# A change to a kernel

A Trainium2 kernel in Tile for eight cores. Each change is traced through the code before it is run; then its result is given, and at the end why.

## The inputs

From the reference program:

~~~python
kernel_name = 'mk_sandwich_d1_jaxref_r8_631e5f'
~~~

The reference program's inputs, by name, type and shape, before any split over the cores:

~~~text
L0_attn_x: bfloat16 [4, 512, 256]
L0_attn_Wq1: bfloat16 [256, 128]
L0_attn_Wq2: bfloat16 [128, 512]
L0_attn_Wk1: bfloat16 [256, 128]
L0_attn_Wk2: bfloat16 [128, 512]
L0_attn_Wv: bfloat16 [256, 512]
L0_attn_Wo: bfloat16 [512, 256]
L0_attn_norm_w: bfloat16 [512]
L0_ffn_W1: bfloat16 [6, 1024, 256]
L0_ffn_B1: bfloat16 [6, 1024]
L0_ffn_W2: bfloat16 [6, 256, 1024]
L0_ffn_B2: bfloat16 [6, 256]
L0_ffn_LN_G: bfloat16 [5, 256]
L0_ffn_LN_B: bfloat16 [5, 256]
~~~

## The kernel

This version passes the check below.

~~~python
import numpy as np
import concourse.bass as bass
from concourse import mybir
from concourse.masks import make_identity
AF = mybir.ActivationFunctionType
ALU = mybir.AluOpType
BF = mybir.dt.bfloat16
F32 = mybir.dt.float32
CORES = ("core_a", "core_b", "hbm")
HALO = 64
NT = HALO + 256
D = 256
NB = 6
def input_shard_spec():
    return {
        "L0_attn_x": (("core_a", "core_b"), None, None),
        "L0_ffn_W1": (None, CORES, None),
        "L0_ffn_W2": (None, None, CORES),
        "L0_ffn_B1": (None, CORES),
    }
PW = 512
SH = 0.5
def kernel(tc, ins, outs):
    nc = tc.nc
    groups = [list(range(8))]
    x = ins["L0_attn_x"]
    out = outs[0]
    mask_src = nc.inline_tensor(
        np.concatenate([np.zeros((128, 1)), np.ones((128, 1))]).astype(np.float32), name="halo_mask")
    with (
        tc.sbuf_pool(name="const", bufs=1) as cp,
        tc.sbuf_pool(name="work", bufs=2) as wp,
        tc.psum_pool(name="ps", bufs=2) as pp,
    ):
        def ph(name="h"):
            return pp.tile([128, 512], F32, tag="h", name=name, bufs=4)
        def py(name="y"):
            return pp.tile([128, 512], F32, tag="y", name=name)
        def pt(dtype=F32, name="t"):
            return pp.tile([128, 512 if dtype == F32 else 1024], dtype, tag="t", name=name)
        half = nc.sync.partition_id() % 2
        x_sb = cp.tile([128, 2, D], BF, name="x_sb")
        x_h = cp.tile([128, D], BF, name="x_h")
        mask = cp.tile([128, 1], F32, name="mask")
        w1s = cp.tile([128, NB, D], BF, name="w1s")
        w2s = cp.tile([128, 2, NB, 128], BF, name="w2s")
        wk1 = cp.tile([128, 2, 128], BF, name="wk1")
        wq1 = cp.tile([128, 2, 128], BF, name="wq1")
        wk2 = cp.tile([128, 512], BF, name="wk2")
        wq2 = cp.tile([128, 512], BF, name="wq2")
        wv = cp.tile([128, 2, 512], BF, name="wv")
        wo = cp.tile([128, 4, D], BF, name="wo")
        prm = cp.tile([32, 128], BF, name="prm")
        gbc = cp.tile([128, 5 * D], BF, name="gbc")
        brow = cp.tile([128, NB * D], BF, name="brow")
        hlf = cp.tile([128, 1], F32, name="hlf")
        warm = cp.tile([128, 1], F32, name="warm")
        nc.vector.memset(hlf[:], 0.5)
        nc.vector.memset(prm[:], 0.0)
        nc.vector.memset(brow[:].bitcast(F32), 0.0)
        nc.vector.memset(brow[64:65, 0:D], 1.0)
        lnb, lng = ins["L0_ffn_LN_B"].rearrange("(o n) d -> o (n d)", o=1), ins["L0_ffn_LN_G"].rearrange("(o n) d -> o (n d)", o=1)
        nc.gpsimd.dma_start(out=brow[0:1, :], in_=ins["L0_ffn_B2"].rearrange("(o n) d -> o (n d)", o=1))
        nc.gpsimd.dma_start(out=brow[32:33, D:], in_=lnb)
        nc.gpsimd.dma_start(out=brow[64:65, D:], in_=lng)
        nc.sync.dma_start(out=x_sb[:], in_=x[0, bass.ds(half * 256, 256), :].rearrange("(t p) d -> p t d", p=128))
        nc.sync.dma_start(out=x_h[0:HALO, :], in_=x[0, bass.ds(half * (256 - HALO), HALO), :])
        nc.sync.dma_start(out=mask[:], in_=mask_src[bass.ds(half * 128, 128), :])
        nc.scalar.dma_start(out=wk1[:], in_=ins["L0_attn_Wk1"].rearrange("(c p) m -> p c m", p=128))
        nc.scalar.dma_start(out=prm[0:6, :], in_=ins["L0_ffn_B1"][:, :])
        nc.scalar.dma_start(out=prm[6:16, :], in_=ins["L0_ffn_LN_G"].rearrange("n (r p) -> (n r) p", p=128))
        nc.scalar.dma_start(out=prm[16:20, :], in_=ins["L0_attn_norm_w"].rearrange("(r p) -> r p", p=128))
        nc.scalar.dma_start(out=wk2[:], in_=ins["L0_attn_Wk2"][:, :])
        nc.scalar.dma_start(out=wq1[:], in_=ins["L0_attn_Wq1"].rearrange("(c p) m -> p c m", p=128))
        nc.scalar.activation(warm[:], hlf[:], AF.Sigmoid)
        nc.sync.dma_start(out=wv[:], in_=ins["L0_attn_Wv"].rearrange("(c p) m -> p c m", p=128))
        nc.sync.dma_start(out=wq2[:], in_=ins["L0_attn_Wq2"][:, :])
        nc.sync.dma_start(out=w1s[:], in_=ins["L0_ffn_W1"].rearrange("n h d -> h n d"))
        nc.sync.dma_start(out=gbc[:], in_=lng.partition_broadcast(128))
        nc.sync.dma_start(out=wo[:], in_=ins["L0_attn_Wo"].rearrange("(c p) m -> p c m", p=128))
        for c in range(2):
            nc.sync.dma_start(out=w2s[:, c], in_=ins["L0_ffn_W2"][:, c * 128:(c + 1) * 128, :].rearrange("n d h -> d n h"))
        ident = cp.tile([128, 128], BF, name="ident")
        make_identity(nc, ident[:])
        nhalf = cp.tile([128, 1], F32, name="nhalf")
        nc.gpsimd.memset(nhalf[:], -0.5)
        mv3 = [cp.tile([128, 2], F32, name=f"mv3_{j}") for j in range(3)]
        bmg = cp.tile([128, NB, D], BF, name="bmg")
        rbc = cp.tile([128, NB, D], F32, name="rbc")
        selb = cp.tile([128, 128], BF, name="selb")
        nc.gpsimd.memset(selb[:], 0.0)
        nc.gpsimd.memset(selb[32:33, :], 1.0 / SH)
        nc.gpsimd.memset(selb[64:65, :], -1.0)
        ones2 = cp.tile([128, 128], BF, name="ones2")
        nc.gpsimd.memset(ones2[:], 0.0)
        nc.gpsimd.memset(ones2[0:1, :], 1.0)
        nc.gpsimd.memset(ones2[32:33, :], 1.0)
        nc.gpsimd.memset(ones2[64:65, :], -SH)
        stats = []
        for k in range(4):
            st = cp.tile([128, 9], F32, name=f"st{k}")
            nc.gpsimd.memset(st[:, 6:8], 0.0)
            nc.gpsimd.memset(st[:, 8:9], 256 * 1e-5)
            stats.append(st)
        scount = [0]
        def rpow(v):
            r = wp.tile([128, 1], F32, name="rstd", bufs=4)
            nc.gpsimd.tensor_tensor(r[:], v, nhalf[:], op=ALU.pow)
            return r
        def stats_of(src, rows=128, eps=True, mv=None):
            st = stats[scount[0] % 4]
            scount[0] += 1
            if mv is None:
                mv = wp.tile([128, 2], F32, name="mv", bufs=4)[:]
            nc.vector.bn_stats(st[0:rows, 0:6], src)
            nc.vector.bn_aggr(mv[0:rows], st[0:rows, 0:9 if eps else 6])
            return mv
        def normed(src):
            mv = stats_of(src)
            r = rpow(mv[:, 1:2])
            xc = wp.tile([128, D], BF, name="xc", bufs=3)
            nc.vector.tensor_scalar(xc[:], src, mv[:, 0:1], None, op0=ALU.subtract)
            xn = wp.tile([128, D], BF, name="xn", bufs=3)
            nc.vector.tensor_scalar(xn[:], xc[:], r[:], SH, op0=ALU.mult, op1=ALU.add)
            return xn
        def transposed(xn, rows=128):
            p = pt(BF, name="xTp")
            for c in range(2):
                nc.tensor.transpose(p[:, c * 128:c * 128 + rows], xn[0:rows, c * 128:(c + 1) * 128], ident[0:rows, 0:rows])
            return p
        pc = cp.tile([128, 32], F32, name="pc")
        b1c = cp.tile([128, 6], F32, name="b1c")
        negw = cp.tile([128, 4], F32, name="negw")
        wos = cp.tile([128, 4, D], BF, name="wos")
        def params():
            p = pt(BF, name="pT")
            nc.tensor.transpose(p[:, 0:32], prm[:], ident[0:32, 0:32])
            nc.vector.tensor_copy(pc[:], p[:, 0:32])
            nc.vector.tensor_scalar(negw[:], pc[:, 16:20], -1.0, None, op0=ALU.mult)
            nc.vector.tensor_scalar(b1c[:], pc[:, 0:6], 1.0 / (SH * 256), None, op0=ALU.mult)
        mineT = cp.tile([128, NB, PW], BF, name="mineT")
        pieces = [(i, 1) for i in range(NB)]
        every = [cp.tile([128, 8, n * PW], BF, name=f"every{i}") for i, n in pieces]
        wg = cp.tile([128, NB - 1, D], BF, name="wg")
        wn = cp.tile([128, NB, D], BF, name="wn")
        cadd = cp.tile([128, NB], F32, name="cadd")
        def spread(dst, sel, k):
            p = pt(name="spread")
            nc.tensor.matmul(p[:], sel[:], brow[:, k * 512:(k + 1) * 512], start=True, stop=True)
            nc.scalar.copy(dst[:, 2 * k:2 * k + 2, :].rearrange("p n d -> p (n d)"), p[:])
        def gain(i):
            nc.gpsimd.tensor_tensor(wg[:, i - 1, :], w1s[:, i, :], gbc[:, (i - 1) * D:i * D], op=ALU.mult)
        def rowsum(i):
            junk = wp.tile([128, D], BF, name="junkb")
            nc.vector.tensor_tensor_reduce(junk[:], w1s[:, i, :], bmg[:, i, :], op0=ALU.mult, op1=ALU.add,
                                           scale=1.0 / 256, scalar=b1c[:, i:i + 1], accum_out=cadd[:, i:i + 1])
        def shift(i):
            src = w1s[:, 0, :] if i == 0 else wg[:, i - 1, :]
            if i < 2:
                nc.vector.tensor_scalar(wn[:, i, :], src, cadd[:, i:i + 1], None, op0=ALU.add)
            else:
                nc.scalar.activation(wn[:, i, :], src, AF.Identity, bias=cadd[:, i:i + 1])
        def turn(i, cp_eng=None):
            p = pt(BF, name="wT")
            for c in range(2):
                nc.tensor.transpose(p[:, c * 128:(c + 1) * 128], wn[:, i, c * 128:(c + 1) * 128], ident[:])
            for c in range(2):
                nc.tensor.transpose(p[:, 256 + c * 128:256 + (c + 1) * 128], w2s[:, c, i, :], ident[:])
            (cp_eng or nc.scalar.copy)(mineT[:, i, :], p[:, 0:512])
        def send(cc, k):
            s, n = pieces[k]
            cc.remote_dma_broadcast_einops(
                every[k][:], mineT[:, s:s + n, :].rearrange("p n f -> p (n f)"), remote_sem=cc.sems[k],
                repeat="R p f -> S p R f")
        xnT = cp.tile([128, 2, NT], BF, name="xnT")
        k1T = cp.tile([128, NT], BF, name="k1T")
        q1T = cp.tile([128, 256], BF, name="q1T")
        def prelude():
            w = ph(name="warmup")
            for c in range(16):
                nc.tensor.matmul(w[:, 0:128], ident[:], ident[:], start=True, stop=True)
            spread(bmg, selb, 0)
            tiles = [(x_sb[:, 0], 128, HALO), (x_sb[:, 1], 128, HALO + 128), (x_h, HALO, 0)]
            r3 = [cp.tile([128, 1], F32, name=f"r3_{j}") for j in range(3)]
            def bnst(j):
                nc.vector.bn_stats(stats[j][0:tiles[j][1], 0:6], tiles[j][0][0:tiles[j][1], :])
            def bnag(j):
                rows = tiles[j][1]
                nc.vector.bn_aggr(mv3[j][0:rows], stats[j][0:rows])
                nc.gpsimd.tensor_tensor(r3[j][0:rows], mv3[j][0:rows, 1:2], nhalf[0:rows], op=ALU.pow)
            bnst(0)
            bnst(1)
            bnag(0)
            bnst(2)
            bnag(1)
            bnag(2)
            ps = []
            for j, (src, rows, col) in enumerate(tiles):
                xn = wp.tile([128, D], BF, name="xn0", bufs=3)
                if j == 2:
                    nc.vector.tensor_tensor(r3[j][0:rows], r3[j][0:rows], mask[0:rows], op=ALU.mult)
                nc.vector.tensor_scalar(xn[0:rows], src[0:rows, :], mv3[j][0:rows, 0:1], r3[j][0:rows],
                                        op0=ALU.subtract, op1=ALU.mult)
                p = transposed(xn, rows)
                nc.scalar.copy(xnT[:, :, col:col + rows], p[:, 0:256].rearrange("p (c t) -> p c t", c=2)[:, :, 0:rows])
            params()
            spread(bmg, selb, 1)
            rowsum(0)
            shift(0)
            rowsum(1)
            p = py(name="k1p")
            for c in range(2):
                nc.tensor.matmul(p[:, 0:NT], wk1[:, c], xnT[:, c, :], start=c == 0, stop=c == 1)
            nc.scalar.copy(k1T[:], p[:, 0:NT])
            p = py(name="q1p")
            for c in range(2):
                nc.tensor.matmul(p[:, 0:256], wq1[:, c], xnT[:, c, HALO:NT], start=c == 0, stop=c == 1)
            att_k(0)
            att_k(1)
            nc.vector.tensor_copy(q1T[:], p[:, 0:256])
            att_v(0)
            att_qm(0)
        oT = cp.tile([128, 4, 256], BF, name="oT")
        ac = [{} for _ in range(4)]
        def att_v(c):
            cs = slice(c * 128, (c + 1) * 128)
            ac[c]["vp"] = ph(name="vp")
            for e in range(2):
                nc.tensor.matmul(ac[c]["vp"][:, 0:NT], wv[:, e, cs], xnT[:, e, :], start=e == 0, stop=e == 1)
        def att_k(c):
            cs = slice(c * 128, (c + 1) * 128)
            t = ac[c]
            for n in ("f", "a", "kv"):
                t[n] = wp.tile([128, NT], F32, name=n)
            t["h"] = wp.tile([128, NT], BF, name="hscan")
            t["q"] = wp.tile([128, 256], BF, name="q")
            t["sq"] = wp.tile([128, 256], BF, name="sq")
            t["ql"] = wp.tile([128, 256], BF, name="ql")
            ac[c]["kp"] = ph(name="kp")
            nc.tensor.matmul(ac[c]["kp"][:, 0:NT], wk2[:, cs], k1T[:], start=True, stop=True)
        def att_qm(c):
            t = ac[c]
            cs = slice(c * 128, (c + 1) * 128)
            t["qp"] = py(name="qp")
            nc.tensor.matmul(t["qp"][:, 0:256], wq2[:, cs], q1T[:], start=True, stop=True)
        def att_f(c):
            nc.scalar.activation(ac[c]["f"][:], ac[c]["kp"][:, 0:NT], AF.Sigmoid)
        def att_a(c):
            nc.scalar.activation(ac[c]["a"][:], ac[c]["f"][:], AF.Sigmoid)
        def att_q(c):
            nc.scalar.activation(ac[c]["sq"][:], ac[c]["qp"][:, 0:256], AF.Sigmoid)
            nc.scalar.copy(ac[c]["ql"][:], ac[c]["qp"][:, 0:256])
            nc.gpsimd.tensor_tensor(ac[c]["q"][:], ac[c]["sq"][:], ac[c]["ql"][:], op=ALU.mult)
        def att_kv(c):
            nc.vector.scalar_tensor_tensor(ac[c]["kv"][:], ac[c]["a"][:], 1.0, ac[c]["vp"][:, 0:NT],
                                           op0=ALU.subtract, op1=ALU.mult)
        def att_scan(c):
            nc.vector.tensor_tensor_scan(ac[c]["h"][:], ac[c]["a"][:], ac[c]["kv"][:], 0.0, op0=ALU.mult, op1=ALU.add)
        def att_o(c):
            eng = nc.vector if c % 2 else nc.gpsimd
            eng.tensor_tensor(oT[:, c, :], ac[c]["q"][:], ac[c]["h"][:, HALO:NT], op=ALU.mult)
        def fold_wo(c):
            nc.scalar.mul(wos[:, c], wo[:, c], negw[:, c:c + 1])
        x1 = [None, None]
        xT = [None, None]
        def to_xT(j, xn):
            p = transposed(xn)
            t = wp.tile([128, 2, 128], BF, name="xT", bufs=4)
            nc.vector.tensor_copy(t[:].rearrange("p c t -> p (c t)"), p[:, 0:256])
            xT[j] = t
        ypre = [None, None]
        def residual(j, u, i):
            res = wp.tile([128, D], BF, name="res", bufs=3)
            if i == 0:
                nc.gpsimd.tensor_tensor(res[:], u[:], rbc[:, 0, :], op=ALU.add)
            else:
                t = wp.tile([128, D], F32, name="ug")
                nc.gpsimd.tensor_tensor(t[:], u[:], gbc[:, (i - 1) * D:i * D], op=ALU.mult)
                nc.gpsimd.tensor_tensor(res[:], t[:], rbc[:, i, :], op=ALU.add)
            ypre[j] = res
        def attn_mm():
            gps = [(pt(name="gram"), py(name="att")) for _ in range(2)]
            for cs in ((0, 1, 2), (3,)):
                for j, (g, p) in enumerate(gps):
                    js = slice(j * 128, (j + 1) * 128)
                    for c in cs:
                        nc.tensor.matmul(p[:, 0:256], oT[:, c, js], wos[:, c], start=c == 0, stop=c == 3)
                    for c in cs:
                        nc.tensor.matmul(g[:, 0:128], oT[:, c, js], oT[:, c, js], start=c == 0, stop=c == 3)
            return gps
        def attn_out(gps):
            mvs, rs, zs, xcs, xns = [], [], [], [], []
            for g, p in gps:
                mv = wp.tile([128, 2], F32, name="mv", bufs=4)
                nc.vector.bn_stats(stats[2][:, 0:6], p[:, 0:256])
                junk = wp.tile([128, 128], F32, name="junk")
                ms = wp.tile([128, 1], F32, name="ms")
                nc.vector.tensor_tensor_reduce(junk[:], g[:, 0:128], ident[:], op0=ALU.mult, op1=ALU.add,
                                               scale=1.0, scalar=512e-6, accum_out=ms[:])
                nc.vector.bn_aggr(mv[:], stats[2][:, 0:6])
                v2 = wp.tile([128, 1], F32, name="v2")
                nc.vector.scalar_tensor_tensor(v2[:], ms[:], 1e-5 / 512, mv[:, 1:2], op0=ALU.mult, op1=ALU.add)
                rs.append(rpow(v2[:]))
                mvs.append(mv)
            def zsub(j):
                zt = wp.tile([128, D], F32, name="z")
                nc.vector.tensor_scalar(zt[:], gps[j][1][:, 0:256], mvs[j][:, 0:1], None, op0=ALU.subtract)
                zs.append(zt)
            def resid(j):
                x1[j] = cp.tile([128, D], F32, name=f"x1_{j}")
                nc.vector.scalar_tensor_tensor(x1[j][:], zs[j][:], rs[j][:], x_sb[:, j], op0=ALU.mult, op1=ALU.add)
            def bnst(j):
                mvs[j] = wp.tile([128, 2], F32, name="mv", bufs=4)
                nc.vector.bn_stats(stats[j][:, 0:6], x1[j][:])
            def bnag(j):
                nc.vector.bn_aggr(mvs[j][:], stats[j][:])
                rs[j] = rpow(mvs[j][:, 1:2])
            def cent(j):
                xc = wp.tile([128, D], BF, name="xc", bufs=3)
                nc.vector.tensor_scalar(xc[:], x1[j][:], mvs[j][:, 0:1], None, op0=ALU.subtract)
                xcs.append(xc)
            def scal(j):
                xn = wp.tile([128, D], BF, name="xn", bufs=3)
                nc.vector.tensor_scalar(xn[:], xcs[j][:], rs[j][:], SH, op0=ALU.mult, op1=ALU.add)
                xns.append(xn)
            zsub(0)
            resid(0)
            zsub(1)
            bnst(0)
            resid(1)
            bnag(0)
            bnst(1)
            cent(0)
            bnag(1)
            scal(0)
            cent(1)
            scal(1)
            to_xT(0, xns[0])
            to_xT(1, xns[1])
            residual(0, xns[0], 0)
            residual(1, xns[1], 0)
            scount[0] = 2
        o_mine = cp.tile([128, 2, D], BF, name="o_mine")
        o_all = [cp.tile([128, 8, D], BF, name=f"o_all{j}") for j in range(2)]
        def final(j, y):
            mv = stats_of(y[:, 0:256])
            r = rpow(mv[:, 1:2])
            z = wp.tile([128, D], F32, name="z")
            nc.vector.tensor_scalar(z[:], y[:, 0:256], mv[:, 0:1], None, op0=ALU.subtract)
            nc.vector.scalar_tensor_tensor(o_mine[:, j], z[:], r[:], x1[j][:], op0=ALU.mult, op1=ALU.add)
        warm2 = cp.tile([128, 1], F32, name="warm2")
        E = mybir.EngineType
        ENG = {E.PE, E.Activation, E.DVE, E.Pool}
        with tc.collective(replica_groups=groups, shared_outs=[e[:] for e in every], sems=NB) as cc:
            with tc.manual_schedule(engines=ENG):
                prelude()
                gain(1)
                att_f(0)
                att_f(1)
                att_a(0)
                att_a(1)
                att_q(0)
                att_v(1)
                att_qm(1)
                att_kv(0)
                att_scan(0)
                shift(1)
                att_o(0)
                att_kv(1)
                att_scan(1)
                att_q(1)
                att_o(1)
                att_k(2)
                att_f(2)
                att_k(3)
                att_f(3)
                att_v(2)
                att_qm(2)
                att_a(2)
                att_a(3)
                att_v(3)
                att_qm(3)
                att_q(2)
                att_q(3)
                att_kv(2)
                att_scan(2)
                att_kv(3)
                att_o(2)
                att_scan(3)
                att_o(3)
                turn(0)
                send(cc, 0)
                for c in range(4):
                    fold_wo(c)
                turn(1)
                send(cc, 1)
                gain(2)
                gain(3)
                spread(bmg, selb, 2)
                nc.scalar.activation(warm2[:], hlf[:], AF.Gelu)
                rowsum(2)
                hot = ph(name="hot")
                for c in range(12):
                    nc.tensor.matmul(hot[:, 0:128], ident[:], ident[:], start=True, stop=True)
                gps = attn_mm()
                for k in range(3):
                    spread(rbc, ones2, k)
                hot = ph(name="hot")
                for c in range(50):
                    nc.tensor.matmul(hot[:, 0:128], ident[:], ident[:], start=True, stop=True)
                attn_out(gps)
                pend = None
                shift(2)
                gain(4)
                gain(5)
                for i in range(3, NB):
                    rowsum(i)
                    shift(i)
                for s in range(2 * NB):
                    i, j = s // 2, s % 2
                    if j == 0:
                        cc.wait_inc(cc.sems[i], 16, acquire=[every[i][:]])
                    w = every[i]
                    t = xT[j]
                    hT = wp.tile([128, 8, 128], BF, name="hT")
                    for b in range(2):
                        hp = ph(name="hp")
                        for r in range(4):
                            for c in range(2):
                                nc.tensor.matmul(hp[:, r * 128:(r + 1) * 128], w[:, b * 4 + r, c * 128:(c + 1) * 128], t[:, c],
                                                 start=c == 0, stop=c == 1)
                        for r in range(0, 4, 2):
                            nc.scalar.activation(hT[:, b * 4 + r:b * 4 + r + 2].rearrange("p r t -> p (r t)"),
                                                 hp[:, r * 128:(r + 2) * 128], AF.Gelu)
                    y = py(name="yf")
                    nc.tensor.matmul(y[:, 0:256], ident[:], ypre[j][:], start=True, stop=False)
                    for r in range(8):
                        nc.tensor.matmul(y[:, 0:256], hT[:, r], w[:, r, 256:512], start=False, stop=r == 7)
                        if r == 2 and pend is not None:
                            to_xT(1 - j, pend)
                            pend = None
                        if r == 4 and s == 0:
                            turn(2)
                    if s in (1, 2, 3):
                        turn(2 + s)
                    if i < NB - 1:
                        pend = normed(y[:, 0:256])
                        residual(j, pend, i + 1)
                    else:
                        final(j, y)
                    if s in (0, 2, 3, 4):
                        send(cc, {0: 2, 2: 3, 3: 4, 4: 5}[s])
        with tc.collective(replica_groups=groups, shared_outs=[o[:] for o in o_all], sems=2) as cc:
            for j in range(2):
                cc.remote_dma_broadcast_einops(o_all[j][:], o_mine[:, j], remote_sem=cc.sems[j], repeat="R p f -> S p R f")
            for j in range(2):
                cc.wait_inc(cc.sems[j], 16, acquire=[o_all[j][:]])
        ov = out.rearrange("b (h t p) d -> t p (b h) d", t=2, p=128)
        for j in range(2):
            nc.sync.dma_start(out=ov[j], in_=o_all[j][:])
~~~

## The check

Each version is built for the chip and then run in the instruction-level simulator with its race detector on. The run must end, and the outputs must be finite and agree with the reference within bounds. A version can fail by a data race, a semaphore race, a deadlock, NaN or inf, wrong values, a read of memory that it has not written, or a refusal by the build. The simulator fills memory that was never written with NaN and refuses most reads of bytes that still belong to an earlier tile. Tile gives a tile its slot at its first write; tiles of one tag take their slots in the order in which the code first writes them, while other ready work may be reordered; a deadlock over slots is found when the kernel is built.

## Change 1, to the kernel above

~~~diff
--- before.py
+++ after.py
@@ -86,21 +86,22 @@
         nc.gpsimd.memset(nhalf[:], -0.5)
         mv3 = [cp.tile([128, 2], F32, name=f"mv3_{j}") for j in range(3)]
         bmg = cp.tile([128, NB, D], BF, name="bmg")
+        nc.vector.memset(bmg[:, 0, :], -1.0)
         rbc = cp.tile([128, NB, D], F32, name="rbc")
         selb = cp.tile([128, 128], BF, name="selb")
-        nc.gpsimd.memset(selb[:], 0.0)
-        nc.gpsimd.memset(selb[32:33, :], 1.0 / SH)
-        nc.gpsimd.memset(selb[64:65, :], -1.0)
+        nc.vector.memset(selb[:], 0.0)
+        nc.vector.memset(selb[32:33, :], 1.0 / SH)
+        nc.vector.memset(selb[64:65, :], -1.0)
         ones2 = cp.tile([128, 128], BF, name="ones2")
-        nc.gpsimd.memset(ones2[:], 0.0)
-        nc.gpsimd.memset(ones2[0:1, :], 1.0)
-        nc.gpsimd.memset(ones2[32:33, :], 1.0)
-        nc.gpsimd.memset(ones2[64:65, :], -SH)
+        nc.vector.memset(ones2[:], 0.0)
+        nc.vector.memset(ones2[0:1, :], 1.0)
+        nc.vector.memset(ones2[32:33, :], 1.0)
+        nc.vector.memset(ones2[64:65, :], -SH)
         stats = []
         for k in range(4):
             st = cp.tile([128, 9], F32, name=f"st{k}")
-            nc.gpsimd.memset(st[:, 6:8], 0.0)
-            nc.gpsimd.memset(st[:, 8:9], 256 * 1e-5)
+            nc.vector.memset(st[:, 6:8], 0.0)
+            nc.vector.memset(st[:, 8:9], 256 * 1e-5)
             stats.append(st)
         scount = [0]
         def rpow(v):
@@ -144,10 +145,10 @@
         wg = cp.tile([128, NB - 1, D], BF, name="wg")
         wn = cp.tile([128, NB, D], BF, name="wn")
         cadd = cp.tile([128, NB], F32, name="cadd")
-        def spread(dst, sel, k):
+        def spread(dst, sel, lo, n):
             p = pt(name="spread")
-            nc.tensor.matmul(p[:], sel[:], brow[:, k * 512:(k + 1) * 512], start=True, stop=True)
-            nc.scalar.copy(dst[:, 2 * k:2 * k + 2, :].rearrange("p n d -> p (n d)"), p[:])
+            nc.tensor.matmul(p[:, 0:n * D], sel[:], brow[:, lo * D:(lo + n) * D], start=True, stop=True)
+            nc.scalar.copy(dst[:, lo:lo + n, :].rearrange("p n d -> p (n d)"), p[:, 0:n * D])
         def gain(i):
             nc.gpsimd.tensor_tensor(wg[:, i - 1, :], w1s[:, i, :], gbc[:, (i - 1) * D:i * D], op=ALU.mult)
         def rowsum(i):
@@ -179,7 +180,6 @@
             w = ph(name="warmup")
             for c in range(16):
                 nc.tensor.matmul(w[:, 0:128], ident[:], ident[:], start=True, stop=True)
-            spread(bmg, selb, 0)
             tiles = [(x_sb[:, 0], 128, HALO), (x_sb[:, 1], 128, HALO + 128), (x_h, HALO, 0)]
             r3 = [cp.tile([128, 1], F32, name=f"r3_{j}") for j in range(3)]
             def bnst(j):
@@ -204,7 +204,7 @@
                 p = transposed(xn, rows)
                 nc.scalar.copy(xnT[:, :, col:col + rows], p[:, 0:256].rearrange("p (c t) -> p c t", c=2)[:, :, 0:rows])
             params()
-            spread(bmg, selb, 1)
+            spread(bmg, selb, 1, 1)
             rowsum(0)
             shift(0)
             rowsum(1)
@@ -231,11 +231,11 @@
             cs = slice(c * 128, (c + 1) * 128)
             t = ac[c]
             for n in ("f", "a", "kv"):
-                t[n] = wp.tile([128, NT], F32, name=n)
-            t["h"] = wp.tile([128, NT], BF, name="hscan")
-            t["q"] = wp.tile([128, 256], BF, name="q")
-            t["sq"] = wp.tile([128, 256], BF, name="sq")
-            t["ql"] = wp.tile([128, 256], BF, name="ql")
+                t[n] = wp.tile([128, NT], F32, name=n, bufs=4)
+            t["h"] = wp.tile([128, NT], BF, name="hscan", bufs=4)
+            t["q"] = wp.tile([128, 256], BF, name="q", bufs=4)
+            t["sq"] = wp.tile([128, 256], BF, name="sq", bufs=4)
+            t["ql"] = wp.tile([128, 256], BF, name="ql", bufs=4)
             ac[c]["kp"] = ph(name="kp")
             nc.tensor.matmul(ac[c]["kp"][:, 0:NT], wk2[:, cs], k1T[:], start=True, stop=True)
         def att_qm(c):
@@ -257,7 +257,7 @@
         def att_scan(c):
             nc.vector.tensor_tensor_scan(ac[c]["h"][:], ac[c]["a"][:], ac[c]["kv"][:], 0.0, op0=ALU.mult, op1=ALU.add)
         def att_o(c):
-            eng = nc.vector if c % 2 else nc.gpsimd
+            eng = nc.vector if c else nc.gpsimd
             eng.tensor_tensor(oT[:, c, :], ac[c]["q"][:], ac[c]["h"][:, HALO:NT], op=ALU.mult)
         def fold_wo(c):
             nc.scalar.mul(wos[:, c], wo[:, c], negw[:, c:c + 1])
@@ -288,58 +288,62 @@
                     for c in cs:
                         nc.tensor.matmul(g[:, 0:128], oT[:, c, js], oT[:, c, js], start=c == 0, stop=c == 3)
             return gps
+        xm = cp.tile([128, 2, D], F32, name="xm")
+        def center_x():
+            for j in range(2):
+                nc.vector.tensor_scalar(xm[:, j], x_sb[:, j], mv3[j][:, 0:1], None, op0=ALU.subtract)
+        zs, r1 = [None, None], [None, None]
         def attn_out(gps):
-            mvs, rs, zs, xcs, xns = [], [], [], [], []
-            for g, p in gps:
-                mv = wp.tile([128, 2], F32, name="mv", bufs=4)
-                nc.vector.bn_stats(stats[2][:, 0:6], p[:, 0:256])
+            T = [{} for _ in gps]
+            def small(j, name):
+                T[j][name] = wp.tile([128, 1], F32, name=name)
+                return T[j][name][:]
+            def bnst(j):
+                T[j]["mv"] = wp.tile([128, 2], F32, name="mv", bufs=4)
+                nc.vector.bn_stats(stats[2 + j][:, 0:6], gps[j][1][:, 0:256])
+            def square(j):
                 junk = wp.tile([128, 128], F32, name="junk")
-                ms = wp.tile([128, 1], F32, name="ms")
-                nc.vector.tensor_tensor_reduce(junk[:], g[:, 0:128], ident[:], op0=ALU.mult, op1=ALU.add,
-                                               scale=1.0, scalar=512e-6, accum_out=ms[:])
-                nc.vector.bn_aggr(mv[:], stats[2][:, 0:6])
-                v2 = wp.tile([128, 1], F32, name="v2")
-                nc.vector.scalar_tensor_tensor(v2[:], ms[:], 1e-5 / 512, mv[:, 1:2], op0=ALU.mult, op1=ALU.add)
-                rs.append(rpow(v2[:]))
-                mvs.append(mv)
+                nc.vector.tensor_tensor_reduce(junk[:], gps[j][0][:, 0:128], ident[:], op0=ALU.mult, op1=ALU.add,
+                                               scale=1.0, scalar=512e-6, accum_out=small(j, "ms"))
+            def bnag(j):
+                nc.vector.bn_aggr(T[j]["mv"][:], stats[2 + j][:, 0:6])
+            def vz(j):
+                nc.vector.scalar_tensor_tensor(small(j, "v2"), T[j]["ms"][:], 1e-5 / 512, T[j]["mv"][:, 1:2],
+                                               op0=ALU.mult, op1=ALU.add)
+                r1[j] = cp.tile([128, 1], F32, name=f"r1_{j}")
+                nc.gpsimd.tensor_tensor(r1[j][:], T[j]["v2"][:], nhalf[:], op=ALU.pow)
             def zsub(j):
-                zt = wp.tile([128, D], F32, name="z")
-                nc.vector.tensor_scalar(zt[:], gps[j][1][:, 0:256], mvs[j][:, 0:1], None, op0=ALU.subtract)
-                zs.append(zt)
-            def resid(j):
-                x1[j] = cp.tile([128, D], F32, name=f"x1_{j}")
-                nc.vector.scalar_tensor_tensor(x1[j][:], zs[j][:], rs[j][:], x_sb[:, j], op0=ALU.mult, op1=ALU.add)
-            def bnst(j):
-                mvs[j] = wp.tile([128, 2], F32, name="mv", bufs=4)
-                nc.vector.bn_stats(stats[j][:, 0:6], x1[j][:])
-            def bnag(j):
-                nc.vector.bn_aggr(mvs[j][:], stats[j][:])
-                rs[j] = rpow(mvs[j][:, 1:2])
+                nc.vector.tensor_scalar(small(j, "nm"), T[j]["mv"][:, 0:1], -1.0, None, op0=ALU.mult)
+                zs[j] = cp.tile([128, D], F32, name=f"z1_{j}")
+                nc.scalar.activation(zs[j][:], gps[j][1][:, 0:256], AF.Identity, bias=T[j]["nm"][:])
+            def cov(j):
+                junk = wp.tile([128, D], F32, name="junkc")
+                nc.vector.tensor_tensor_reduce(junk[:], xm[:, j], gps[j][1][:, 0:256], op0=ALU.mult, op1=ALU.add,
+                                               scale=2.0 / 256, scalar=0.0, accum_out=small(j, "c2"))
+            def var_a(j):
+                nc.vector.tensor_scalar(small(j, "va"), T[j]["mv"][:, 1:2], r1[j][:], T[j]["c2"][:], op0=ALU.mult, op1=ALU.add)
+            def var_b(j):
+                nc.vector.tensor_scalar(small(j, "vb"), T[j]["va"][:], r1[j][:], mv3[j][:, 1:2], op0=ALU.mult, op1=ALU.add)
+                T[j]["r2"] = rpow(T[j]["vb"][:])
             def cent(j):
-                xc = wp.tile([128, D], BF, name="xc", bufs=3)
-                nc.vector.tensor_scalar(xc[:], x1[j][:], mvs[j][:, 0:1], None, op0=ALU.subtract)
-                xcs.append(xc)
+                T[j]["xc"] = wp.tile([128, D], BF, name="xc", bufs=3)
+                nc.vector.scalar_tensor_tensor(T[j]["xc"][:], zs[j][:], r1[j][:], xm[:, j], op0=ALU.mult, op1=ALU.add)
             def scal(j):
-                xn = wp.tile([128, D], BF, name="xn", bufs=3)
-                nc.vector.tensor_scalar(xn[:], xcs[j][:], rs[j][:], SH, op0=ALU.mult, op1=ALU.add)
-                xns.append(xn)
-            zsub(0)
-            resid(0)
-            zsub(1)
-            bnst(0)
-            resid(1)
-            bnag(0)
-            bnst(1)
-            cent(0)
-            bnag(1)
-            scal(0)
-            cent(1)
+                T[j]["xn"] = wp.tile([128, D], BF, name="xn", bufs=3)
+                nc.vector.tensor_scalar(T[j]["xn"][:], T[j]["xc"][:], T[j]["r2"][:], SH, op0=ALU.mult, op1=ALU.add)
+            for f, j in ((bnst, 0), (square, 0), (bnag, 0), (vz, 0), (zsub, 0), (cov, 0), (bnst, 1), (square, 1),
+                         (var_a, 0), (bnag, 1), (var_b, 0), (vz, 1), (zsub, 1), (cov, 1), (cent, 0), (var_a, 1),
+                         (scal, 0), (var_b, 1), (cent, 1)):
+                f(j)
+            to_xT(0, T[0]["xn"])
+            residual(0, T[0]["xn"], 0)
             scal(1)
-            to_xT(0, xns[0])
-            to_xT(1, xns[1])
-            residual(0, xns[0], 0)
-            residual(1, xns[1], 0)
-            scount[0] = 2
+            to_xT(1, T[1]["xn"])
+            residual(1, T[1]["xn"], 0)
+            scount[0] = 0
+        def resid(j):
+            x1[j] = cp.tile([128, D], F32, name=f"x1_{j}")
+            nc.vector.scalar_tensor_tensor(x1[j][:], zs[j][:], r1[j][:], x_sb[:, j], op0=ALU.mult, op1=ALU.add)
         o_mine = cp.tile([128, 2, D], BF, name="o_mine")
         o_all = [cp.tile([128, 8, D], BF, name=f"o_all{j}") for j in range(2)]
         def final(j, y):
@@ -366,56 +370,52 @@
                 att_scan(0)
                 shift(1)
                 att_o(0)
-                att_kv(1)
-                att_scan(1)
-                att_q(1)
-                att_o(1)
                 att_k(2)
                 att_f(2)
                 att_k(3)
                 att_f(3)
+                att_kv(1)
+                att_scan(1)
+                att_a(2)
                 att_v(2)
                 att_qm(2)
-                att_a(2)
                 att_a(3)
                 att_v(3)
+                att_q(1)
+                att_o(1)
                 att_qm(3)
                 att_q(2)
                 att_q(3)
                 att_kv(2)
                 att_scan(2)
+                for c in range(4):
+                    fold_wo(c)
                 att_kv(3)
                 att_o(2)
                 att_scan(3)
                 att_o(3)
                 turn(0)
                 send(cc, 0)
-                for c in range(4):
-                    fold_wo(c)
-                turn(1)
-                send(cc, 1)
                 gain(2)
                 gain(3)
-                spread(bmg, selb, 2)
                 nc.scalar.activation(warm2[:], hlf[:], AF.Gelu)
-                rowsum(2)
+                center_x()
                 hot = ph(name="hot")
                 for c in range(12):
                     nc.tensor.matmul(hot[:, 0:128], ident[:], ident[:], start=True, stop=True)
                 gps = attn_mm()
-                for k in range(3):
-                    spread(rbc, ones2, k)
                 hot = ph(name="hot")
-                for c in range(50):
+                for c in range(28):
                     nc.tensor.matmul(hot[:, 0:128], ident[:], ident[:], start=True, stop=True)
                 attn_out(gps)
-                pend = None
-                shift(2)
+                turn(1)
+                send(cc, 1)
                 gain(4)
                 gain(5)
-                for i in range(3, NB):
-                    rowsum(i)
-                    shift(i)
+                spread(rbc, ones2, 0, 2)
+                spread(bmg, selb, 2, 2)
+                spread(bmg, selb, 4, 2)
+                pend = None
                 for s in range(2 * NB):
                     i, j = s // 2, s % 2
                     if j == 0:
@@ -436,20 +436,26 @@
                     nc.tensor.matmul(y[:, 0:256], ident[:], ypre[j][:], start=True, stop=False)
                     for r in range(8):
                         nc.tensor.matmul(y[:, 0:256], hT[:, r], w[:, r, 256:512], start=False, stop=r == 7)
-                        if r == 2 and pend is not None:
+                        if r == 4 and pend is not None:
                             to_xT(1 - j, pend)
                             pend = None
-                        if r == 4 and s == 0:
-                            turn(2)
-                    if s in (1, 2, 3):
+                    if s < 4:
+                        rowsum(2 + s)
+                        shift(2 + s)
                         turn(2 + s)
+                    if s == 0:
+                        spread(rbc, ones2, 2, 2)
+                    if s == 4:
+                        spread(rbc, ones2, 4, 2)
+                    if s in (5, 6):
+                        resid(s - 5)
                     if i < NB - 1:
                         pend = normed(y[:, 0:256])
                         residual(j, pend, i + 1)
                     else:
                         final(j, y)
-                    if s in (0, 2, 3, 4):
-                        send(cc, {0: 2, 2: 3, 3: 4, 4: 5}[s])
+                    if s < 4:
+                        send(cc, 2 + s)
         with tc.collective(replica_groups=groups, shared_outs=[o[:] for o in o_all], sems=2) as cc:
             for j in range(2):
                 cc.remote_dma_broadcast_einops(o_all[j][:], o_mine[:, j], remote_sem=cc.sems[j], repeat="R p f -> S p R f")
~~~

### Trace

1. The diff, hunk by hunk.
- Constants: `bmg[:, 0, :]` gets a DVE memset of -1.0, and the memsets of `selb`, `ones2` and `st` move from Pool to DVE.
- `spread` takes `lo, n` in place of `k`, using PSUM tag "t" and columns `0:n*D`.
- Prelude: `spread(bmg, selb, 0)` goes, and `spread(bmg, selb, 1)` becomes `spread(bmg, selb, 1, 1)`.
- `att_k`: SBUF tags f, a, kv, hscan, q, sq, ql go to `bufs=4`.
- `att_o`: chunk 2 moves from Pool to DVE.
- `attn_out` is rewritten around `xm`, `zs`, `r1`, with the variance by covariance. `resid` moves out of it.
- Main order: attention calls are reordered, `fold_wo` comes earlier, and `turn(1)`/`send(cc, 1)` go behind `attn_out`. The `rbc` spreads and later `bmg` spreads also move behind it.
- Loop: `rowsum`, `shift`, `turn`, `send` for 2+s run at s<4, the remaining `rbc` spreads at s=0 and s=4, and `resid` at s=5, 6.

2. Constants. Can the memset stand in for the matmul on block 0? Row 32 of `brow` is zero in columns 0:256, because `lnb` goes to `brow[32:33, D:]`. Row 64 holds 1.0 there and `selb` row 64 is -1.0, so the old product was -1.0, and the memset is equal. DVE memsets of bf16 and fp32 SBUF tiles are legal. `ones2`, `selb` and the stats columns are still written before their readers in code order. This closes.

3. `spread` indices. `(1,1)` reads `brow[:, 256:512]` and writes `bmg[:, 1:2, :]`. `(2,2)` reads 512:1024 and writes blocks 2, 3. `(4,2)` reads 1024:1536 and writes blocks 4, 5. `brow` is 6*256=1536 wide, so the last is in bounds. At most 512 fp32 go into one bank. `rowsum(0)` reads the memset block and `rowsum(1)` reads the `(1,1)` block, both written earlier.

4. Attention order and the four "h" slots. First writes: warmup, kp0, kp1, vp0, vp1, kp2, kp3, vp2, vp3, hot.
- vp1 takes the warmup slot.
- kp2 needs kp0 released by `att_f(0)`, and kp3 needs `att_f(1)`. Both lie earlier on Activation.
- vp2 needs at worst `att_kv(0)`, which is earlier on DVE.
- vp3 needs at worst `att_kv(1)`, written before `att_a(2)`. Its inputs `att_a(1)` and vp1 are earlier.

No engine waits on something behind itself.

5. Tag "y", two slots: k1p, q1p, qp0, qp1, qp2, qp3. qp2 needs `att_q(0)`. qp3 needs `att_q(1)`, which sits before `att_qm(3)` in the code and whose input qp1 was computed long before. On Activation `att_a(2)` and `att_a(3)` come ahead of `att_q(1)`. They need only kp2 and kp3, which precede qp3 on PE. No cycle. The two "att" tiles then wait on `att_q(2)` and `att_q(3)`, both already placed.

6. `bufs=4` for seven tags adds 2*(3*1280 + 640 + 3*512) = 12032 bytes per partition. `xm` adds 2048, and `z1_0`, `z1_1` replace the "z" use with 2048. The largest item is `every`, 6*8192 = 49152 bytes, and the rest is a few KiB each, far under the limit of about 208 KiB.

7. `attn_out` arithmetic. Is the variance formula right? `xm` is x minus its mean, and `c2` is 2/256 times the sum of xm*att, which is twice the covariance. `va = var(att)*r1 + c2` and `vb = va*r1 + var(x)`, with `mv3[j][:, 1:2]` already carrying the epsilon term from the nine-column aggregate. This is var(x + r1*(att-mean)) plus epsilon. `zs` comes from Identity with bias -mean. `cov` has one PSUM input and one SBUF input, within the VectorE limit of one PSUM tensor input. Names set in T are written before they are read: `bnst, square, bnag, vz, zsub, cov, var_a, var_b, cent, scal` respects each.

8. Who writes `rbc` before `attn_out` reads it? `attn_out` ends with `residual(0, T[0]["xn"], 0)` and `residual(1, T[1]["xn"], 0)`. The body of `residual` is unchanged: for `i == 0` it issues `nc.gpsimd.tensor_tensor(res[:], u[:], rbc[:, 0, :], op=ALU.add)`. Before the change, `for k in range(3): spread(rbc, ones2, k)` stood between `attn_mm()` and `attn_out(gps)`. That loop is deleted. The only writers left are `spread(rbc, ones2, 0, 2)`, after `attn_out(gps)`, `turn(1)`, `send(cc, 1)` and the gains, and the two spreads inside the loop at s=0 and s=4.

9. Could another line fill block 0 first? `rbc` is made by `cp.tile([128, NB, D], F32, name="rbc")` with no memset; the new memset goes to `bmg`. The prelude spreads target `bmg` only. So at the first read no write to `rbc` exists in the code.

10. Could the machine run the spread ahead of the read? The tile access history follows code order, so the later Activation copy into `rbc[:, 0:2, :]` is a write after a read and must wait for the two Pool adds. The Pool adds have no producer of `rbc` to wait on. So the read comes first on every schedule. Since a tile gets its slot at its first write, `rbc` has none when block 0 is read. If the bytes were read anyway they would be NaN, entering `res`, then `ypre[j]`, then `y` through the identity matmul.

11. Remaining `rbc` blocks. Block 1 is read by `residual(j, pend, 1)` at s=0 and 1, after the pre-loop spread. Block 2 is read at s=2, after the spread at s=0. Block 4 is read at s=6, after the spread at s=4. Only block 0 is early.

12. Loop tail and sends. s=0..3 send pieces 2..5. The waits for pieces 2, 3, 4, 5 come at s=4, 6, 8, 10, so each send precedes its wait. `bmg` blocks 2..5 are spread before the loop and `gain(2..5)` are done, so `rowsum` and `shift` have their inputs. `x1[0]` and `x1[1]` are made at s=5 and 6, and read by `final` at s=10 and 11. `wos` is folded before `attn_mm`. These close.

13. Weighing. Slots, semaphores, space and arithmetic hold. One fault is certain on every schedule: the Pool add in `residual(0, ..., 0)` reads `rbc[:, 0, :]` before any instruction writes it, because its spread was moved behind `attn_out`. NaN in the outputs would only be its consequence. The forecast is a failure by a read of memory never written.

Verdict before the run: it reads memory that it has not written, or goes out of bounds (chance of passing: 3 in 100).

### Result

The version read memory that it had not written, or went out of bounds.

~~~text
concourse.bass_interp.WorkerFailure: Worker process crashed during simulation: 3 (exit code 1), 4 (exit code 1), 5 (exit code 1), 6 (exit code 1), 7 (exit code 1), 8 (exit code 1)
Worker 3 raised RuntimeError: Attempt to read data for sbuf tensor rbc_157 (id: 28) accessed memory that's uninitialized
(The other workers' errors are in this exception's `raised`, and on stderr.)
~~~

## Trying a fix

Steps 8 to 10 of the trace found this fault. The refused tensor `rbc_157` is `rbc`; worker 3's message says uninitialized, which matches `residual(0, T[0]["xn"], 0)` reading `rbc[:, 0, :]` before `spread(rbc, ones2, 0, 2)`. That spread must stand before `attn_out(gps)`.

~~~diff
--- before.py
+++ after.py
@@ -401,4 +401,5 @@
                 nc.scalar.activation(warm2[:], hlf[:], AF.Gelu)
                 center_x()
+                spread(rbc, ones2, 0, 2)
                 hot = ph(name="hot")
                 for c in range(12):
@@ -413,5 +414,4 @@
                 gain(4)
                 gain(5)
-                spread(rbc, ones2, 0, 2)
                 spread(bmg, selb, 2, 2)
                 spread(bmg, selb, 4, 2)
~~~

Blocks 0 and 1 of `rbc` are now written before both Pool adds. The spread takes a "t" slot between `turn(0)` and the two "gram" tiles; its predecessors and its own slot are released by Activation copies that stand before `attn_mm()`, so no cycle arises. Space is unchanged. Blocks 2 to 5 keep their later spreads. The remaining risk is a fault in the rewritten variance or loop that the early stop hid. Chance of passing: 88 in 100.

The patched version passed the check.

The run confirms that writing blocks 0 and 1 of `rbc` earlier suffices; the patched version was not run on a chip. The patch cures the fault. It gives up the late place of one spread: its matmul and Activation copy stand ahead of `attn_out(gps)` again, and now ahead of `attn_mm()` too, where they did not stand before the change. "must stand before `attn_out(gps)`" is too strict: inside it, ahead of `residual(0, T[0]["xn"], 0)`, would also write block 0 before its first read.

## Why change 1 failed

The rule: a read such as this Pool add's, of SBUF that no instruction has written, is refused, as the check and the message say, and dependency tracking lets a read wait only for writes that stand before it in the code. Before the change, the loop `for k in range(3): spread(rbc, ones2, k)` ahead of `attn_out(gps)` supplied that earlier write.

A chip would be harmed (not run): the add would take whatever bytes SBUF held, and `ypre[j]` carries them through the identity matmul into `y` and the outputs.

The trace in hindsight. The forecast was right, and for the real cause. Steps 8 to 10 decided it.

Step 6's "adds 2*(3*1280 + 640 + 3*512) = 12032 bytes" holds: `NT` is 320, 3840 + 640 + 1536 = 6016, and twice that is 12032. Its "`z1_0`, `z1_1` replace the "z" use" holds only inside `attn_out`: `final` still allocates `z`, so the 2048 bytes are added.

The patched version keeps the rest of the change, so the doubts on slots, space and the covariance formula are settled for the simulator.

To carry over. When a change moves the instruction that fills a constant tile past a call, open that call's body, helpers included, and check that none of its reads of the tile now comes before the first write of the bytes it reads.
